# Re-ordering the first-to-second batch hand-over of the FFN block: PE interleave, ScalarE and VectorE order, and the ordering of `xn_full` reuse

A Trainium2 kernel in raw Bass, reviewed for correctness before it was run.

## The reference

~~~python
import numpy as np
import jax
import jax.numpy as jnp
def _softmax(x, axis=-1):
    return jax.nn.softmax(x, axis=axis)
def _gelu(x):
    return jax.nn.gelu(x, approximate=True)
def _silu(x):
    return jax.nn.silu(x)
def _sigmoid(x):
    return jax.nn.sigmoid(x)
def _layernorm(x, axis=-1, eps=1e-05):
    m = jnp.mean(x, axis=axis, keepdims=True)
    v = jnp.var(x, axis=axis, keepdims=True)
    return (x - m) / jnp.sqrt(v + eps)
def _scatter_add(tgt, idx, src, axis=0):
    return tgt.at[idx].add(src)
def _segment_sum(src, seg, n):
    return jax.ops.segment_sum(src, seg, n)
kernel_name = 'mk_recurrent_d1_jaxref_r4_b42087'
def setup_inputs(seed: int=0):
    np.random.seed(seed)
    _w = jnp.asarray
    def _L0_attn_setup():
        import jax, jax.numpy as jnp
        import numpy as np
        EMBED = 1024
        HEADS = 16
        HEAD_DIM = EMBED // HEADS
        ROT = 64
        B, S = (1, 512)
        MASK_VAL = -1000000000.0
        def _rotate_every_two(x):
            r = jnp.stack((x[..., 1::2], x[..., ::2]), axis=-1)
            return r.reshape(x.shape)
        def _fixed_pos_embedding(seq_len, rot_dim):
            inv_freq = 1.0 / 10000.0 ** (jnp.arange(0, rot_dim, 2, dtype=jnp.float32) / rot_dim)
            t = jnp.arange(seq_len, dtype=jnp.float32)
            sinusoid = jnp.einsum('i,j->ij', t, inv_freq)
            return (jnp.sin(sinusoid), jnp.cos(sinusoid))
        def _apply_rotary(x, sin, cos):
            sin = jnp.repeat(sin[None, :, None, :], 2, axis=3)
            cos = jnp.repeat(cos[None, :, None, :], 2, axis=3)
            return x * cos + _rotate_every_two(x) * sin
        key = jax.random.key(seed)
        ks = jax.random.split(key, 5)
        sc = 0.02
        return {'hidden_states': jax.random.normal(ks[0], (B, S, EMBED), jnp.float32), 'Wq': jax.random.normal(ks[1], (EMBED, EMBED), jnp.float32) * sc, 'Wk': jax.random.normal(ks[2], (EMBED, EMBED), jnp.float32) * sc, 'Wv': jax.random.normal(ks[3], (EMBED, EMBED), jnp.float32) * sc, 'Wo': jax.random.normal(ks[4], (EMBED, EMBED), jnp.float32) * sc}
    _L0_attn_in = _L0_attn_setup()
    def _L0_ffn_setup():
        import jax, jax.numpy as jnp
        import numpy as np
        @jax.custom_vjp
        def ste_sign(w):
            return jnp.sign(w)
        def _ste_fwd(w):
            return (jnp.sign(w), w)
        def _ste_bwd(w, g):
            mask = ((w > -1) & (w < 1)).astype(g.dtype)
            return (g * mask,)
        ste_sign.defvjp(_ste_fwd, _ste_bwd)
        key = jax.random.key(seed)
        k = jax.random.split(key, 6)
        B, S, H, O, E = (4, 512, 1024, 1024, 8)
        return {'x': jax.random.normal(k[0], (B, S, H), dtype=jnp.float32), 'weight': jax.random.normal(k[1], (O, H), dtype=jnp.float32) * 0.02, 'bias': jax.random.normal(k[2], (O,), dtype=jnp.float32) * 0.02, 'gate_w': jax.random.normal(k[3], (E, H), dtype=jnp.float32) * 0.02, 'in_channel_scale': jax.random.normal(k[4], (E, H), dtype=jnp.float32), 'out_channel_scale': jax.random.normal(k[5], (E, O), dtype=jnp.float32)}
    _L0_ffn_in = _L0_ffn_setup()
    _d = {'L0_attn_hidden_states': _L0_attn_in['hidden_states'], 'L0_attn_Wq': _L0_attn_in['Wq'], 'L0_attn_Wk': _L0_attn_in['Wk'], 'L0_attn_Wv': _L0_attn_in['Wv'], 'L0_attn_Wo': _L0_attn_in['Wo'], 'L0_ffn_weight': _L0_ffn_in['weight'], 'L0_ffn_bias': _L0_ffn_in['bias'], 'L0_ffn_gate_w': _L0_ffn_in['gate_w'], 'L0_ffn_in_channel_scale': _L0_ffn_in['in_channel_scale'], 'L0_ffn_out_channel_scale': _L0_ffn_in['out_channel_scale']}
    _x0 = _d['L0_attn_hidden_states']
    _d['L0_attn_hidden_states'] = jax.random.normal(jax.random.fold_in(jax.random.key(seed), 1), (4, 512, 1024), dtype=_x0.dtype)
    del _x0
    return _d
def reference(L0_attn_hidden_states, L0_attn_Wq, L0_attn_Wk, L0_attn_Wv, L0_attn_Wo, L0_ffn_weight, L0_ffn_bias, L0_ffn_gate_w, L0_ffn_in_channel_scale, L0_ffn_out_channel_scale):
    def _L0_attn_ref(hidden_states, Wq, Wk, Wv, Wo):
        import jax, jax.numpy as jnp
        import numpy as np
        EMBED = 1024
        HEADS = 16
        HEAD_DIM = EMBED // HEADS
        ROT = 64
        B, S = (1, 512)
        MASK_VAL = -1000000000.0
        def _rotate_every_two(x):
            r = jnp.stack((x[..., 1::2], x[..., ::2]), axis=-1)
            return r.reshape(x.shape)
        def _fixed_pos_embedding(seq_len, rot_dim):
            inv_freq = 1.0 / 10000.0 ** (jnp.arange(0, rot_dim, 2, dtype=jnp.float32) / rot_dim)
            t = jnp.arange(seq_len, dtype=jnp.float32)
            sinusoid = jnp.einsum('i,j->ij', t, inv_freq)
            return (jnp.sin(sinusoid), jnp.cos(sinusoid))
        def _apply_rotary(x, sin, cos):
            sin = jnp.repeat(sin[None, :, None, :], 2, axis=3)
            cos = jnp.repeat(cos[None, :, None, :], 2, axis=3)
            return x * cos + _rotate_every_two(x) * sin
        b, s, e = hidden_states.shape
        q = (hidden_states @ Wq).reshape(b, s, HEADS, HEAD_DIM)
        k = (hidden_states @ Wk).reshape(b, s, HEADS, HEAD_DIM)
        v = (hidden_states @ Wv).reshape(b, s, HEADS, HEAD_DIM)
        sin, cos = _fixed_pos_embedding(s, ROT)
        q = jnp.concatenate([_apply_rotary(q[..., :ROT], sin, cos), q[..., ROT:]], axis=-1)
        k = jnp.concatenate([_apply_rotary(k[..., :ROT], sin, cos), k[..., ROT:]], axis=-1)
        q = q.transpose(0, 2, 1, 3)
        k = k.transpose(0, 2, 1, 3)
        v = v.transpose(0, 2, 1, 3)
        logits = jnp.einsum('bhqd,bhkd->bhqk', q, k)
        causal = jnp.tril(jnp.ones((s, s), dtype=bool))[None, None]
        logits = jnp.where(causal, logits, MASK_VAL)
        logits = logits / jnp.sqrt(jnp.float32(HEAD_DIM))
        attn = jax.nn.softmax(logits, axis=-1)
        out = jnp.einsum('bhqk,bhkd->bhqd', attn, v)
        out = out.transpose(0, 2, 1, 3).reshape(b, s, e)
        return out @ Wo
    def _L0_ffn_ref(x, weight, bias, gate_w, in_channel_scale, out_channel_scale):
        import jax, jax.numpy as jnp
        import numpy as np
        @jax.custom_vjp
        def ste_sign(w):
            return jnp.sign(w)
        def _ste_fwd(w):
            return (jnp.sign(w), w)
        def _ste_bwd(w, g):
            mask = ((w > -1) & (w < 1)).astype(g.dtype)
            return (g * mask,)
        ste_sign.defvjp(_ste_fwd, _ste_bwd)
        B, S, H = x.shape
        xf = x.reshape(-1, H)
        router_logits = xf @ gate_w.T
        routing = jax.nn.softmax(router_logits.astype(jnp.float32), axis=1).astype(x.dtype)
        in_scale = routing @ in_channel_scale
        out_scale = routing @ out_channel_scale
        wb = ste_sign(weight)
        out = xf * in_scale @ wb.T * out_scale + bias
        return out.reshape(B, S, -1)
    x = L0_attn_hidden_states
    xn = _layernorm(x, axis=-1)
    s = _L0_attn_ref(xn, L0_attn_Wq, L0_attn_Wk, L0_attn_Wv, L0_attn_Wo)
    g = _silu(_L0_ffn_ref(xn, L0_ffn_weight, L0_ffn_bias, L0_ffn_gate_w, L0_ffn_in_channel_scale, L0_ffn_out_channel_scale))
    x = x + s * g
    return x
_drawn_inputs = setup_inputs
def setup_inputs(seed=0):
    import zlib
    import numpy as np
    out = dict(_drawn_inputs(seed))
    spreads = {}
    factors = {'L0_ffn_bias': 64.0}
    for name, (base, spread) in spreads.items():
        noise = np.random.default_rng([zlib.crc32(name.encode()), seed]).standard_normal(out[name].shape)
        drawn = base * np.exp(spread * noise) if base else spread * noise
        out[name] = jnp.asarray(drawn.astype(out[name].dtype))
    for name, factor in factors.items():
        out[name] = (out[name] * factor).astype(out[name].dtype)
    return out
~~~

## The kernel before

This version passed the check below.

Parts that the change does not touch are left out, as marked.

~~~python
from contextlib import ExitStack
import concourse.bass as bass
from concourse import mybir
F32 = mybir.dt.float32
F32R = mybir.dt.float32r
ALU = mybir.AluOpType
ACT = mybir.ActivationFunctionType
AX = mybir.AxisListType
P = 128
BATCH, SEQ, EMBED = 4, 512, 1024
KT = EMBED // P
QT = SEQ // P
HEADS, HEAD_DIM = 16, 64
PAIRS = HEADS // 2
EXPERTS = 8
HALF = EMBED // 2
LN_EPS = 1e-5
STEPS = 2 * 2 * PAIRS
WARM = (22, 6, 2, 7, 2)
MASK = -1.0e9 / 8.0
FAR = 3.0e38
PHI, PLO = 0, 1
SCORE_BANKS = (((3, 0),), ((2, 0), (0, 384)), ((1, 0),))
PT_BANKS = (((0, 0),), ((1, 0), (3, 384)), ((2, 0),))
PT_WIDTH = (512, 512, 256)
P_COL = {3: 0, 2: 512, 0: 896, 1: 1024}
PT_COL = {0: 0, 1: 512, 3: 896, 2: 1024}
# ... lines 28 to 34 left out
STRIP = 32
ROUNDS = tuple((j, 0, QT) for j in range(BATCH))
def round_of(tile):
    return tile // QT
def ffn_block(nc, block, io, keep, xn, xn_store, z_store):
    with ExitStack() as ctx:
        def sb(name, shape, dt):
            return ctx.enter_context(nc.sbuf_tensor(name, shape, dt))
        def psum(name, shape, dt=F32):
            return ctx.enter_context(nc.psum_tensor(name, shape, dt))
        sem = keep["sem"]
        x_tiles, xn_full, xs_full = keep["x_tiles"], keep["xn_full"], keep["xs_full"]
        X_SLOT = (0, 1, 2, 5, 3, 4, 0, 1, 2, 5, 3, 4, 0, 1, 2, 5)
# ... lines 48 to 69 left out
        X_BANKS = {1: 1, 2: 0}
# ... lines 71 to 81 left out
        ON_DVE = KT - 2
        xs_dve_high, xs_dve_low = sem("ff_xs_dve_high"), sem("ff_xs_dve_low")
        x_tr, x_full, x_lo = sem("ff_x_tr"), sem("ff_x_full"), sem("ff_x_lo")
        first_hi, first_lo = sem("ff_first_hi"), sem("ff_first_lo")
        xn_out = [sem(f"ff_xn_out{i}") for i in range(2)]
# ... lines 87 to 93 left out
        ALL_SCALED = KT * len(ROUNDS)
# ... lines 95 to 106 left out
        def xs_buffer(r, k):
            if r == 0 and k % 4 >= 2:
                return z[:, 1, (k % 2) * SEQ:(k % 2 + 1) * SEQ]
            return xs_full[:, k % 2, :]
        def low_count(n, b):
            return 2 * (n - QT) + b + 1
        def tokens(r):
# ... lines 114 to 117 left out
        def _(sp):
# ... lines 119 to 126 left out
            def load_table(c):
                sp.dma_start(chan_rows[:, c, :], (io["in_scale"], io["out_scale"])[c]).then_inc(chan_in_sem[c], 16)
            def store_xn(j):
                if j == 0:
                    sp.wait_ge(first_lo, QT)
                else:
                    sp.wait_ge(x_lo, 8 * j)
                sp.dma_start(xn_store[j, :, 0, :, :], raw(xn[j][PHI][:])).then_inc(xn_out[j], 16)
                sp.dma_start(xn_store[j, :, 1, :, :], raw(xn[j][PLO][:])).then_inc(xn_out[j], 16)
# ... lines 136 to 181 left out
        def _(pe):
            def x_transposes(n):
                pe.wait_ge(normed, n + 1)
                for b in range(2):
                    if n == 3:
                        pe.wait_ge(x_full, b + 1)
                    elif QT <= n <= 2 * QT:
                        pe.wait_ge(x_full, 2 * (n - 1) + b + 1)
                    elif n > 2 * QT:
                        pe.wait_ge(x_lo, low_count(n - 1, b))
                    if n >= QT and n % QT == 0:
                        pe.wait_ge(scaled, KT * (n // QT))
# ... lines 194 to 218 left out
            def route_transposes(r):
# ... lines 220 to 222 left out
                last.then_inc(route_tr, 1)
            def in_scale(r, k):
                toks = tokens(r)
                if k == 0:
                    pe.wait_ge(route_sb, r + 1)
                    pe.wait_ge(x_full, 2 * tiles_in(r))
                    if r >= 2:
                        pe.wait_ge(x_lo, low_count(tiles_in(r) - 1, 1))
                if KT * r + k >= 2:
                    pe.wait_ge(scaled, KT * r + k - 1)
                pe.matmul(tr_ps[:, k % 2, :, :].rearrange("p a b -> p (a b)")[:, 0:toks.stop - toks.start],
                          keep["chan_in"][:, k * P:(k + 1) * P], route_t[:, ROUNDS[r][0] % 2, toks],
                          start=True, stop=True).then_inc(sc_mm, 1)
            def ffn(n, ks):
                j, t = divmod(n, QT)
                r = round_of(n)
                tok = slice(t * P, (t + 1) * P)
                for k in ks:
                    if k == 0 and n == 1:
                        pe.wait_ge(x_full, 4)
                    elif k == 0:
                        pe.wait_ge(z_mul, n - 1)
                    if k % 4 == 0:
# ... lines 246 to 248 left out
                        pe.matmul(osc_ps[:], route_t[:, j % 2, tok], keep["chan_out"][:, h * HALF:(h + 1) * HALF],
                                  start=True, stop=True).then_inc(osc_mm, 1)
                    if t == ROUNDS[r][1]:
                        wait_xs_low(pe, r, k)
                    for part in (xs_hi, xs_lo):
                        for o in range(2):
                            last = pe.matmul(z_ps[n % 2][:, o, :], part[:, k, tok],
                                             keep["sign_t"][:, k, o * HALF:(o + 1) * HALF],
                                             start=(k == 0 and part is xs_hi), stop=(k == KT - 1 and part is xs_lo))
                    if t == QT - 1 and k < KT - 1:
                        last.then_inc(xs_free, 1)
                if ks[-1] == KT - 1:
                    last.then_inc(z_mm, 1)
            def first_part(k, part):
                for o in range(2):
                    last = pe.matmul(z_ps[0][:, o, :], part[:, k, 0:P], keep["sign_t"][:, k, o * HALF:(o + 1) * HALF],
                                     start=(k == 0 and part is xs_hi), stop=(k == KT - 1 and part is xs_lo))
                return last
            def first_tile():
                pe.wait_ge(x_full, 6)
                for k in range(KT + 1):
                    if k % 4 == 0 and k < KT:
                        h = k // 4
                        if h == 1:
                            pe.wait_ge(osc_sb, 1)
                        pe.matmul(osc_ps[:], route_t[:, 0, 0:P], keep["chan_out"][:, h * HALF:(h + 1) * HALF],
                                  start=True, stop=True).then_inc(osc_mm, 1)
                    if k < KT:
                        wait_xs_high(pe, 0, k)
                        pe.wait_ge(signed, k + 1)
                        first_part(k, xs_hi)
                    if k + 3 < KT:
                        in_scale(0, k + 3)
                    if k >= 1:
                        wait_xs_low(pe, 0, k - 1)
                        last = first_part(k - 1, xs_lo)
                last.then_inc(z_mm, 1)
            pe.wait_ge(ident_copies, 1)
            warm(WARM[0])
            x_transposes(0)
            x_transposes(1)
            pe.wait_ge(gate_in, 16)
            gate(0, (0, 1))
            warm(WARM[1])
            x_transposes(2)
            x_transposes(3)
            gate(0, (2, 3))
            warm(WARM[2])
            gate_transposes(0)
            warm(WARM[3])
            route_transposes(0)
            warm(WARM[4])
            pe.wait_ge(chan_lo, 1)
            for k in range(3):
                in_scale(0, k)
            pe.wait_ge(chan_lo, 2)
            first_tile()
            for j in range(BATCH):
                more = j + 1 < BATCH
                m = QT * (j + 1)
                if j >= 1:
                    for k in range(4):
                        in_scale(j, k + 4)
                        ffn(QT * j, (k,))
                    ffn(QT * j, range(4, 6))
                    if more:
                        x_transposes(m)
                    ffn(QT * j, range(6, KT))
                if j == 0:
                    ffn(1, range(4))
                    x_transposes(4)
                    ffn(1, range(4, 7))
                    x_transposes(5)
                    ffn(1, range(7, KT))
                    ffn(2, range(4))
                    x_transposes(6)
                    ffn(2, range(4, 5))
                    x_transposes(7)
                    ffn(2, range(5, 7))
                    gate(1)
                    ffn(2, range(7, KT))
                    ffn(3, range(2))
                    gate_transposes(1)
                    ffn(3, range(2, 5))
                    route_transposes(1)
                    ffn(3, range(5, 6))
                    for k in range(6, KT):
                        ffn(3, (k,))
                        in_scale(1, k - 6)
                    for k in range(2, 4):
                        in_scale(1, k)
                else:
                    ffn(QT * j + 1, range(2))
                    if more:
                        x_transposes(m + 1)
                    ffn(QT * j + 1, range(2, 7))
                    if more:
                        x_transposes(m + 2)
                    ffn(QT * j + 1, range(7, KT))
                    ffn(QT * j + 2, range(2))
                    if more:
                        x_transposes(m + 3)
                    ffn(QT * j + 2, range(2, 5))
                    if more:
                        gate(j + 1)
                    ffn(QT * j + 2, range(5, 7))
                    if more:
                        gate_transposes(j + 1)
                    ffn(QT * j + 2, range(7, KT))
                    ffn(QT * j + 3, range(4))
                    if more:
                        route_transposes(j + 1)
                    for k in range(4, KT):
                        ffn(QT * j + 3, (k,))
                        if more:
                            in_scale(j + 1, k - 4)
        @block.scalar
        def _(act):
            def sign(t):
                act.wait_ge(w_in[t], 16)
                act.activation(keep["sign_t"][:, t, :], weight_row(t), ACT.Sign).then_inc(signed, 1)
            def ln_root(i, count):
                act.wait_ge(ln_var, i + 1)
                act.activation(ln[:, 1, 0:count], ln[:, 0, 0:count], ACT.Sqrt).then_inc(ln_sqrt, 1)
            def x_high(n):
                j, t = divmod(n, QT)
                tok = slice(t * P, (t + 1) * P)
                if j == 1 and t == 0:
                    act.wait_ge(signed, KT)
                if j >= 2 and t == 0:
                    act.wait_ge(xn_out[j % 2], 32)
                    act.wait_ge(gate_mm, j - 1)
                for b in range(2):
                    ks = slice(4 * b, 4 * b + 4)
                    act.wait_ge(x_tr, 2 * n + b + 1)
                    act.activation(xn[j % 2][PHI][:, ks, tok], x_bank(n, b), ACT.Copy)
                    if j >= 1 and t == 0:
                        act.wait_ge(scaled, KT * j)
                    if j == 1:
                        act.wait_ge(first_lo, t + 1)
                    act.activation(xn_full[:, ks, tok], x_bank(n, b), ACT.Copy).then_inc(x_full, 1)
            def x_copy(n):
                tok = slice(n * P, (n + 1) * P)
                for b in range(2):
                    act.wait_ge(x_tr, 2 * n + b + 1)
                    act.activation(xn_full[:, 4 * b:4 * b + 4, tok], x_bank(n, b), ACT.Copy).then_inc(x_full, 1)
            def first_high(n):
                tok = slice(n * P, (n + 1) * P)
                act.wait_ge(x_full, 2 * n + 2)
                act.activation(xn[0][PHI][:, :, tok], xn_full[:, :, tok], ACT.Copy).then_inc(first_hi, 1)
            def gate_copy(r):
                act.wait_ge(gate_mm, r + 1)
                act.activation(logit_t[:], small_ps[:], ACT.Copy).then_inc(gate_sb, 1)
            def chan_high(c):
                act.wait_ge(chan_in_sem[c], 16)
                act.activation(keep[("chan_in", "chan_out")[c]][:], chan_rows[:, c, :], ACT.Copy).then_inc(chan_hi, 1)
            def route_exp(r):
                count = ROUNDS[r][2] - ROUNDS[r][1]
                act.wait_ge(shifted, r + 1)
                act.activation(route_e[:, 0:count, :], route[:, 0:count, :], ACT.Exp).then_inc(expd, 1)
            def exp_table():
                act.activation(route_e[0:1, 0, 0:1], ln[0:1, 1, 0:1], ACT.Exp)
            def route_copy(r):
                toks = tokens(r)
                act.wait_ge(route_tr, r + 1)
                act.activation(route_t[:, ROUNDS[r][0] % 2, toks], small_ps[:, 0:toks.stop - toks.start], ACT.Copy)\
                   .then_inc(route_sb, 1)
            def xs_high(r, ks):
                j, toks = ROUNDS[r][0], tokens(r)
                for k in ks:
                    act.wait_ge(scaled, KT * r + k + 1)
                    if j >= 1:
                        if k < KT - 1:
                            act.wait_ge(xs_free, (KT - 1) * (j - 1) + k + 1)
                        else:
                            act.wait_ge(z_mm, QT * j)
                    act.activation(xs_hi[:, k, toks], xs_buffer(r, k)[:, toks], ACT.Copy).then_inc(xs_h, 1)
            def out_scale(n, h):
                act.wait_ge(osc_mm, 2 * n + h + 1)
                if n >= 1 and h == 0:
                    act.wait_ge(z_mul, n)
                act.activation(out_sc[:, h, :], osc_ps[:], ACT.Copy).then_inc(osc_sb, 1)
            ln_root(0, 2)
            x_copy(0)
            x_copy(1)
            ln_root(1, 2)
            sign(0)
            chan_high(0)
            x_copy(2)
            x_copy(3)
            exp_table()
            gate_copy(0)
            sign(1)
            route_exp(0)
            chan_high(1)
            route_copy(0)
            sign(2)
            xs_high(0, range(2))
            sign(3)
            xs_high(0, range(2, 3))
            sign(4)
            xs_high(0, range(3, 4))
            sign(5)
            xs_high(0, range(4, 5))
            out_scale(0, 0)
            sign(6)
            sign(7)
            xs_high(0, range(5, ON_DVE))
            out_scale(0, 1)
            ln_root(2, 2)
            first_high(2)
            first_high(3)
            out_scale(1, 0)
            x_high(4)
            out_scale(1, 1)
            x_high(5)
            ln_root(3, 2)
            out_scale(2, 0)
            x_high(6)
            out_scale(2, 1)
            x_high(7)
            exp_table()
            gate_copy(1)
            out_scale(3, 0)
            route_exp(1)
            route_copy(1)
            out_scale(3, 1)
            xs_high(1, range(4))
            ln_root(4, 2)
            for j in range(1, BATCH):
                more = j + 1 < BATCH
                n = QT * j
                m = n + QT
                out_scale(n, 0)
                xs_high(j, range(4, KT))
                out_scale(n, 1)
                if not more:
                    act.wait_ge(scaled, ALL_SCALED)
                    act.wait_ge(x_tr, 2 * BATCH * QT)
                    for w in range(3):
                        act.wait_ge(keep["w_in"][w], 16)
                        act.activation(keep["w_hi"][w][:].rearrange("p k n -> p (k n)"), w_rows[:, w, :], ACT.Copy)\
                           .then_inc(keep["w_high"], 1)
                if more:
                    x_high(m)
                if more:
                    ln_root(2 * j + 3, 2)
                out_scale(n + 1, 0)
                if more:
                    x_high(m + 1)
                out_scale(n + 1, 1)
                if more:
                    x_high(m + 2)
                out_scale(n + 2, 0)
                if more:
                    x_high(m + 3)
                if m + 4 < BATCH * QT:
                    ln_root(2 * j + 4, 2)
                if more:
                    gate_copy(j + 1)
                out_scale(n + 2, 1)
                if more:
                    route_exp(j + 1)
                out_scale(n + 3, 0)
                if more:
                    route_copy(j + 1)
                out_scale(n + 3, 1)
                if more:
                    xs_high(j + 1, range(4))
        @block.vector
        def _(dve):
            chain = [0]
            roots = [0]
            def then(ins):
                chain[0] += 1
                ins.then_inc(ln_a, 1)
                dve.wait_ge(ln_a, chain[0])
            def ln_tile(n, t, halves=range(2)):
                slot = X_SLOT[n + t]
                dve.wait_ge(x_in[slot], 16 * X_SLOT[:n + t + 1].count(slot))
                for h in halves:
                    last = dve.bn_stats(stats[:, t, h, :], x_tile[n + t][:, h * HALF:(h + 1) * HALF])
                return last
            def ln_moments(last, count):
                then(last)
                for t in range(count):
                    last = dve.bn_aggr(moments[:, t, :], stats[:, t, :, :])
                then(last)
                dve.tensor_scalar(ln[:, 0, 0:count], moments[:, 0:count, 1], LN_EPS, None, ALU.add).then_inc(ln_var, 1)
            def ln_stats(n, count):
                for t in range(count):
                    last = ln_tile(n, t)
                ln_moments(last, count)
            def ln_inverse(count):
                roots[0] += 1
                dve.wait_ge(ln_sqrt, roots[0])
                then(dve.reciprocal(ln[:, 2, 0:count], ln[:, 1, 0:count]))
                then(dve.tensor_tensor(ln[:, 3, 0:count], ln[:, 2, 0:count], ln[:, 2, 0:count], ALU.mult))
                then(dve.tensor_tensor(ln[:, 4, 0:count], ln[:, 3, 0:count], ln[:, 0, 0:count], ALU.mult))
                then(dve.tensor_scalar(ln[:, 5, 0:count], ln[:, 4, 0:count], -0.5, 1.5, ALU.mult, ALU.add))
                then(dve.tensor_tensor(ln[:, 6, 0:count], ln[:, 2, 0:count], ln[:, 5, 0:count], ALU.mult))
            def ln_apply(n, t):
                dve.tensor_scalar(x_tile[n + t], x_tile[n + t], moments[:, t, 0:1], ln[:, 6, t:t + 1],
                                  ALU.subtract, ALU.mult).then_inc(normed, 1)
            def ln_finish(n, count):
                ln_inverse(count)
                for t in range(count):
                    ln_apply(n, t)
            def layer_norm(n):
                ln_stats(n, 2)
                ln_finish(n, 2)
            def x_low(n):
                j, t = divmod(n, QT)
                tok = slice(t * P, (t + 1) * P)
                for b in range(2):
# ... lines 564 to 566 left out
                    dve.tensor_tensor(xn[j % 2][PLO][:, ks, tok], whole, raw(xn[j % 2][PHI][:, ks, tok]),
                                      ALU.subtract).then_inc(x_lo, 1)
            def first_high(n):
                tok = slice(n * P, (n + 1) * P)
# ... lines 571 to 579 left out
                count = ROUNDS[r][2] - ROUNDS[r][1]
                rt, re, rm = route[:, 0:count, :], route_e[:, 0:count, :], route_m[:, :, 0:count]
                wide = [P, count, EXPERTS]
                dve.wait_ge(gate_tr, r + 1)
                terms = small_ps[:].rearrange("p (t c e) -> p t e c", t=QT, e=STRIP)[:, 0:count, 0:EXPERTS]
                then(dve.tensor_reduce(rt, terms, AX.X, ALU.add))
                then(dve.tensor_reduce(rm[:, 0, :], rt, AX.X, ALU.max))
                dve.tensor_tensor(rt, rt, rm[:, 0, :].unsqueeze(2).to_broadcast(wide), ALU.subtract).then_inc(shifted, 1)
                dve.wait_ge(expd, r + 1)
                then(dve.tensor_reduce(rm[:, 1, :], re, AX.X, ALU.add))
                then(dve.reciprocal(rm[:, 2, :], rm[:, 1, :]))
                then(dve.tensor_tensor(rt, re, rm[:, 2, :].unsqueeze(2).to_broadcast(wide), ALU.mult))
                if r >= 1:
                    dve.wait_ge(route_tr, r)
                else:
                    dve.wait_ge(route_zero, 1)
                dve.tensor_copy(route4[:, 0:count, 0:EXPERTS], rt)
                then(dve.tensor_copy(route4[:, 0:count, 64:64 + EXPERTS], rt))
                for c in (32, 96):
                    dve.tensor_tensor(route4[:, 0:count, c:c + EXPERTS], rt, raw(route4[:, 0:count, 0:EXPERTS]),
                                      ALU.subtract).then_inc(route_ok, 1)
            def scale(r, ks):
                toks = tokens(r)
                for k in ks:
                    dve.wait_ge(sc_mm, KT * r + k + 1)
                    if r == 0 and k >= 4:
                        wait_xs_low(dve, 0, k - 4)
                    elif r >= 1:
                        wait_xs_low(dve, r, k - 2) if k >= 2 else wait_xs_low(dve, r - 1, KT + k - 2)
                    dve.tensor_tensor(xs_buffer(r, k)[:, toks],
                                      tr_ps[:, k % 2, :, :].rearrange("p a b -> p (a b)")[:, 0:toks.stop - toks.start],
                                      xn_full[:, k, toks], ALU.mult).then_inc(scaled, 1)
            def split_chunk(k):
                dve.wait_ge(scaled, k + 1)
                dve.tensor_copy(xs_hi[:, k, :], xs_buffer(0, k)).then_inc(xs_dve_high, 1)
                dve.wait_ge(xs_dve_high, k - ON_DVE + 1)
                dve.tensor_tensor(xs_lo[:, k, :], xs_buffer(0, k), raw(xs_hi[:, k, :]), ALU.subtract).then_inc(xs_dve_low, 1)
            def chan_low(c):
                table = keep[("chan_in", "chan_out")[c]]
                dve.wait_ge(chan_hi, c + 1)
                dve.tensor_tensor(table[64:P, :], chan_rows[64:P, c, :], raw(table[64:P, :]), ALU.subtract).then_inc(chan_lo, 1)
            def z_scale(n):
                dve.wait_ge(z_mm, n + 1)
                dve.wait_ge(osc_sb, 2 * n + 2)
                if n >= 2:
                    dve.wait_ge(z_out[n % 2], 16 * (n // 2))
                dve.tensor_tensor(z[:, n % 2, :].rearrange("p (a b) -> p a b", a=2), z_ps[n % 2][:], out_sc[:],
                                  ALU.mult).then_inc(z_mul, 1)
            dve.wait_ge(idents, 2)
            dve.tensor_copy(keep["ident_r"][:], keep["ident"][:]).then_inc(ident_copies, 1)
            layer_norm(0)
            layer_norm(2)
            chan_low(0)
            first_high(0)
            first_low(0)
            first_high(1)
            router(0)
            chan_low(1)
            scale(0, range(3))
            ln_tile(4, 0, (0,))
            scale(0, range(3, 4))
            ln_tile(4, 0, (1,))
            scale(0, range(4, 5))
            ln_tile(4, 1, (0,))
            scale(0, range(5, 6))
            ln_moments(ln_tile(4, 1, (1,)), 2)
            scale(0, range(6, KT))
            for k in range(ON_DVE, KT):
                split_chunk(k)
            first_low(1)
            ln_finish(4, 2)
            z_scale(0)
            ln_stats(6, 2)
            ln_finish(6, 2)
            first_low(2)
            z_scale(1)
            first_low(3)
            x_low(4)
            x_low(5)
            z_scale(2)
            router(1)
            scale(1, range(4))
            x_low(6)
            x_low(7)
            ln_stats(8, 2)
            z_scale(3)
            for j in range(1, BATCH):
                more = j + 1 < BATCH
                n = QT * j
                m = n + QT
                scale(j, range(4, KT))
                if j == 1:
                    ln_finish(m, 2)
                if more:
                    ln_stats(m + 2, 2)
                    x_low(m)
                z_scale(n)
                if more:
                    ln_finish(m + 2, 2)
                    x_low(m + 1)
                z_scale(n + 1)
                if more:
                    x_low(m + 2)
                    x_low(m + 3)
                if m + 4 < BATCH * QT:
                    layer_norm(m + 4)
                if more:
                    router(j + 1)
                z_scale(n + 2)
                if more:
                    scale(j + 1, range(4))
                z_scale(n + 3)
        @block.gpsimd
        def _(pool):
            def xs_low(r, ks):
                toks = tokens(r)
                for k in ks:
                    wait_xs_high(pool, r, k)
                    pool.tensor_tensor(xs_lo[:, k, toks], xs_buffer(r, k)[:, toks], raw(xs_hi[:, k, toks]), ALU.subtract)\
                        .then_inc(xs_l[k % 2], 1)
            def z_bias(n):
                pool.wait_ge(z_mul, n + 1)
                pool.tensor_tensor(z[:, n % 2, :], z[:, n % 2, :], keep["bias"][:], ALU.add).then_inc(z_add, 1)
            pool.memset(keep["ident"][:], 0.0).then_inc(idents, 1)
            pool.wait_ge(idents, 1)
            pool.affine_select(out=keep["ident"][:], in_=keep["ident"][:], compare_op=ALU.not_equal, fill=1.0,
                               base=0, pattern=[[-1, P]], channel_multiplier=1).then_inc(idents, 1)
            pool.memset(raw(route4[:]), 0.0).then_inc(route_zero, 1)
            pool.wait_ge(idents, 2)
            pool.wait_ge(route_zero, 1)
            xs_low(0, range(ON_DVE))
            pool.wait_ge(bias_in, 16)
            z_bias(0)
            z_bias(1)
            z_bias(2)
            xs_low(1, range(4))
            for j in range(1, BATCH):
                n = QT * j
                xs_low(j, range(4, KT))
                z_bias(n - 1)
                for t in range(3):
                    z_bias(n + t)
                    if j == BATCH - 1:
                        pool.wait_ge(keep["w_high"], t + 1)
                        pool.tensor_tensor(keep["w_lo"][t][:].rearrange("p k n -> p (k n)"), w_rows[:, t, :],
                                           raw(keep["w_hi"][t][:]).rearrange("p k n -> p (k n)"), ALU.subtract)\
                            .then_inc(keep["w_ready"][t], 1)
                if j + 1 < BATCH:
                    xs_low(j + 1, range(4))
                else:
                    z_bias(n + 3)
def attention_block(nc, block, io, keep, xn, xn_store, z_store, att_store, out):
    with ExitStack() as ctx:
        def sb(name, shape, dt):
            return ctx.enter_context(nc.sbuf_tensor(name, shape, dt))
        def psum(name, shape):
            return ctx.enter_context(nc.psum_tensor(name, shape, F32))
        sem = keep["sem"]
        w_raw = [keep["w_stage"][:, m, :].rearrange("p (k n) -> p k n", k=KT) for m in range(3)]
        w_hi, w_lo = keep["w_hi"], keep["w_lo"]
        rope = keep["rope"]
        turning = sb("at_turning", [P, 2, 2, SEQ], F32)
        swapped = [turning[:, 0, c, :] for c in range(2)]
        turned = [turning[:, 1, c, :] for c in range(2)]
        with ExitStack() as loop_only:
            def lsb(name, shape, dt):
                return loop_only.enter_context(nc.sbuf_tensor(name, shape, dt))
# ... lines 747 to 810 left out
        WO_ON_DVE = (3, 5, 7)
        TILES = BATCH * QT
        PLAIN = 4
        ROUNDS_W = (TILES - PLAIN) // 2
        A11, S1, S2, S4, S3, A12, A22 = range(7)
        T1, T2, T3, T4 = range(4)
        SUM_ORDER = (S1, S2, S4, S3)
        HIGH_ORDER = ((A11, A12, A22, S1, S2, S4, S3), (A11, S1, S2, S4, S3, A12, A22))
# ... lines 819 to 858 left out
        def _(sp):
# ... lines 860 to 893 left out
            def load_att(n):
# ... lines 895 to 898 left out
                if n >= PLAIN + 4:
                    q = (n - PLAIN) // 2 - 2
                    sp.wait_ge(att_sums, 4 * (q + 1))
                    wait_row_low(sp, q, (2, 3)[n % 2])
                elif n >= PLAIN + 2:
                    sp.wait_ge(y_out[0], 16 * (n - PLAIN - 1))
                elif n >= PLAIN:
                    sp.wait_ge(att_split_dve, n - PLAIN + 1)
                elif n >= 2:
                    sp.wait_ge(att_split, n - 1)
                tok = slice((n % QT) * P, (n % QT + 1) * P)
# ... lines 910 to 918 left out
            def load_x(n):
                if n == 2:
                    wait_wo(sp, 5)
                elif n == 3:
                    sp.wait_ge(y_out[1], 16)
                elif n in (PLAIN, PLAIN + 1):
                    sp.wait_ge(sum_low_dve, 4 * QT)
                elif n >= PLAIN + 2 and n % 2 == 0:
                    sp.wait_ge(y_out[0], 16 * (n // 2))
                elif n >= PLAIN + 2:
                    sp.wait_ge(y_out[1], 16 * (n // 2 - 1))
                sp.dma_start(x_tile(n), io["x"][tile_rows(n), :]).then_inc(x_in[x_place(n)], 16)
# ... lines 931 to 933 left out
            def load_rows(k):
                if k == 0:
                    sp.wait_ge(qk_ready, 2 * STEPS)
                    sp.wait_ge(v_tr, STEPS)
                    sp.wait_ge(scored, 6 * STEPS - 6)
                elif k == 1:
                    wait_wo(sp, 6)
                    wait_wo(sp, 7)
# ... lines 942 to 1014 left out
        def _(pe):
            def project(i, s, b, m, ks=range(KT)):
                bank = (0, 1, 0)[m]
                if ks[0] == 0:
# ... lines 1019 to 1022 left out
                    if m == 2:
                        pe.wait_ge(rot_read, 2 * s + 1)
                    elif later(s, 1):
                        pe.wait_ge((v_copied, v_ready)[m], s)
                hi, lo = xn[b]
# ... lines 1028 to 1053 left out
            def prob_transposes(n, h, uses):
                if uses[0] == 0:
                    pe.wait_ge(normed, n + 1)
                for u in uses:
                    tiles = PT_BANKS[u]
                    if u == 2:
                        pe.wait_ge(pt_ready, 3 * n + 1)
                    elif later(n, 1):
                        pe.wait_ge(pt_ready, 3 * n - (0, 1)[u])
                    for kt, col in tiles:
# ... lines 1064 to 1160 left out
            def strassen(q):
                a, b, c = banks[q % 2]
                if q == 0:
                    pe.wait_ge(merged, 2 * STEPS)
                elif q == 1:
                    pe.wait_ge(y_mul, 2 * PLAIN)
                else:
# ... lines 1168 to 1193 left out
        def _(act):
# ... lines 1195 to 1341 left out
            def op_hi(q, op):
                if q >= 1:
                    act.wait_ge(product_done, 7 * (q - 1) + op + 1)
                elif op in (S1, S2):
                    act.wait_ge(y_mm, PLAIN - 1)
                elif op in (S3, S4):
                    act.wait_ge(y_mm, PLAIN)
                elif op == A22:
                    act.wait_ge(att_out[1], 16 * 2 * PAIRS)
                if op in (A11, A12, A22):
# ... lines 1352 to 1410 left out
        def _(dve):
# ... lines 1412 to 1572 left out
            def block_out(q, which, p, o, last):
# ... lines 1574 to 1583 left out
                if last:
                    ins.then_inc(y_add, 1)
                elif q == ROUNDS_W - 1:
                    ins.then_inc(half_add, 1)
            def block_21(q):
# ... lines 1589 to 1738 left out
def build(nc, x, wq, wk, wv, wo, weight_t, bias, gate_t, in_scale, out_scale, rope, out):
    io = {"x": x.rearrange("b s e -> (b s) e"), "wq": wq, "wk": wk, "wv": wv, "wo": wo, "weight_t": weight_t, "bias": bias,
          "gate_t": gate_t, "in_scale": in_scale, "out_scale": out_scale, "rope": rope}
    xn_store = nc.dram_tensor("xn_store", (2, P, 2, KT, SEQ), F32, kind="Internal").ap()
    z_store = nc.dram_tensor("z_store", (BATCH * SEQ, EMBED), F32, kind="Internal").ap()
    att_store = nc.dram_tensor("att_store", (STEPS, P, SEQ), F32, kind="Internal").ap()
    with ExitStack() as whole:
        def sb(ctx, name, shape, dt):
            return ctx.enter_context(nc.sbuf_tensor(name, shape, dt))
        def sem(name):
            return whole.enter_context(nc.semaphore(name))
# ... lines 1750 to 1776 left out
_INS = ['L0_attn_hidden_states', 'L0_attn_Wq', 'L0_attn_Wk', 'L0_attn_Wv', 'L0_attn_Wo', 'L0_ffn_weight', 'L0_ffn_bias',
        'L0_ffn_gate_w', 'L0_ffn_in_channel_scale', 'L0_ffn_out_channel_scale']
def rope_table():
# ... lines 1780 to 1782 left out
    angle = np.tile(np.repeat(angle, 2, axis=0), (2, 1))
    cos, sin = np.cos(angle).astype(np.float32), np.sin(angle).astype(np.float32)
    return np.stack([cos * np.float32(0.125), sin * np.float32(0.125), cos, sin]).astype(np.float32)
def laid_out(name, array):
    import numpy as np
    if name == 'L0_ffn_weight':
        array = np.transpose(array)
    elif name == 'L0_ffn_gate_w':
        rows = np.zeros((P, KT, STRIP), array.dtype)
        rows[:, :, 0:EXPERTS] = np.transpose(np.reshape(array, (EXPERTS, KT, P)), (2, 1, 0))
        array = rows.reshape(P, KT * STRIP)
    elif name in ('L0_ffn_in_channel_scale', 'L0_ffn_out_channel_scale'):
        rows = np.zeros((4, 32, EMBED), array.dtype)
        rows[:, 0:EXPERTS, :] = array
        array = rows.reshape(P, EMBED)
    return np.ascontiguousarray(array)
def kernel(**inputs):
# ... lines 1800 to 1805 left out
    for name in _INS:
        a = laid_out(name, inputs[name])
        arrays[f"in_{name}_dram"] = a
        args.append(nc.dram_tensor(f"in_{name}_dram", a.shape, _mybir.dt.from_np(a.dtype), kind="ExternalInput").ap())
    rope = rope_table()
    arrays["in_rope_dram"] = rope
    args.append(nc.dram_tensor("in_rope_dram", rope.shape, _mybir.dt.float32, kind="ExternalInput").ap())
    args.append(nc.dram_tensor("out_0_dram", (BATCH, SEQ, EMBED), _mybir.dt.float32, kind="ExternalOutput").ap())
# ... lines 1814 to 1817 left out
~~~

## The change

The change tightens the hand-over from batch 0 to batch 1 in the hand-synchronised FFN block. Transposes, gate and routing work move earlier among the PE matmuls, and `in_scale(1, 0..3)` is spread over the last four chunks of `ffn(3)`. LayerNorm of tiles 8 and 9 runs complete before the second routing, so its square root is done before the Exp table is brought in. `x_low(5)` and `x_low(7)` move later on VectorE, and a new `x_lo` wait in `x_high` protects `xn_full` from being overwritten for batch 2 while batch 1's low parts are still being formed.

~~~diff
--- before.py
+++ after.py
@@ -319,25 +319,21 @@
                     x_transposes(4)
                     ffn(1, range(4, 7))
                     x_transposes(5)
                     ffn(1, range(7, KT))
-                    ffn(2, range(4))
+                    ffn(2, range(1))
                     x_transposes(6)
-                    ffn(2, range(4, 5))
+                    ffn(2, range(1, 3))
                     x_transposes(7)
-                    ffn(2, range(5, 7))
+                    ffn(2, range(3, 6))
                     gate(1)
-                    ffn(2, range(7, KT))
-                    ffn(3, range(2))
+                    ffn(2, range(6, KT))
                     gate_transposes(1)
-                    ffn(3, range(2, 5))
+                    ffn(3, range(4))
                     route_transposes(1)
-                    ffn(3, range(5, 6))
-                    for k in range(6, KT):
+                    for k in range(4, KT):
                         ffn(3, (k,))
-                        in_scale(1, k - 6)
-                    for k in range(2, 4):
-                        in_scale(1, k)
+                        in_scale(1, k - 4)
                 else:
                     ffn(QT * j + 1, range(2))
                     if more:
                         x_transposes(m + 1)
@@ -385,8 +381,10 @@
                     if j >= 1 and t == 0:
                         act.wait_ge(scaled, KT * j)
                     if j == 1:
                         act.wait_ge(first_lo, t + 1)
+                    elif j == 2:
+                        act.wait_ge(x_lo, low_count(QT + t, 1))
                     act.activation(xn_full[:, ks, tok], x_bank(n, b), ACT.Copy).then_inc(x_full, 1)
             def x_copy(n):
                 tok = slice(n * P, (n + 1) * P)
                 for b in range(2):
@@ -460,22 +458,22 @@
             first_high(3)
             out_scale(1, 0)
             x_high(4)
             out_scale(1, 1)
+            ln_root(3, 2)
             x_high(5)
-            ln_root(3, 2)
             out_scale(2, 0)
             x_high(6)
+            x_high(7)
             out_scale(2, 1)
-            x_high(7)
+            ln_root(4, 2)
             exp_table()
             gate_copy(1)
             out_scale(3, 0)
             route_exp(1)
             route_copy(1)
             out_scale(3, 1)
             xs_high(1, range(4))
-            ln_root(4, 2)
             for j in range(1, BATCH):
                 more = j + 1 < BATCH
                 n = QT * j
                 m = n + QT
@@ -650,27 +648,26 @@
             ln_finish(4, 2)
             z_scale(0)
             ln_stats(6, 2)
             ln_finish(6, 2)
+            z_scale(1)
             first_low(2)
-            z_scale(1)
             first_low(3)
+            layer_norm(8)
             x_low(4)
-            x_low(5)
             z_scale(2)
             router(1)
+            x_low(5)
             scale(1, range(4))
             x_low(6)
-            x_low(7)
-            ln_stats(8, 2)
             z_scale(3)
             for j in range(1, BATCH):
                 more = j + 1 < BATCH
                 n = QT * j
                 m = n + QT
                 scale(j, range(4, KT))
                 if j == 1:
-                    ln_finish(m, 2)
+                    x_low(7)
                 if more:
                     ln_stats(m + 2, 2)
                     x_low(m)
                 z_scale(n)
~~~

## The check

The check is the build for the chip, then a run in the instruction-level simulator with its race detector on. The run must end, and the outputs must be finite and agree with the reference within bounds. The ways it can end:

A. it passes
B. a data race: two accesses to the same memory (SBUF, PSUM or DRAM) that nothing orders, a PSUM bank conflict among them
C. a semaphore race: a wait that different increments can meet, or an increment or clear that is not ordered with a wait and can change what the wait sees
D. deadlock or hang: instructions wait on each other for ever, whether the build finds the cycle, the simulator stops, or the run times out
E. NaN or inf turns up in an output or on the way
F. wrong values: finite, but they differ from the reference by more than the check allows
G. a read of memory that was never written or still holds another tile's data, or an access out of bounds
H. the build refuses the kernel: no space, an operand or instruction that the hardware rules do not allow, or a check of the builder such as low-precision accumulation
I. the chip stops the program with an error

## The review, before the run

**`xn_full` reuse.** `x_transposes(5..8)` wait on `x_full` and not on `x_lo`, so `x_low(4..7)` must read `xn_full`, not the PSUM bank.
- Formerly `wait_ge(scaled, 16)` in `x_high(8)` covered all four, because VectorE ran them before `scale(1, 4..7)`. `x_low(7)` now follows that scale.
- The new wait is `low_count(QT + t, 1)` = 2t+2, that is 2, 4, 6, 8. `x_low` still runs in order 4, 5, 6, 7 with two increments each. Each overwritten token slice is covered. Safe.
- Batch 3 needs no such wait, since `x_transposes(n > 8)` and `in_scale(r >= 2)` hold the bank until `x_lo`.

**LayerNorm counts.** `ln_root(0..7)` pairs with eight `ln_var` increments and eight `ln_inverse` calls. The fifth of each is now `layer_norm(8)`, and removing `ln_finish(m, 2)` balances it. `X_SLOT` gives tiles 8 and 9 slots 2 and 5, each at its second load.

**Deadlock trace.**
- `ln_finish(6)` needs `ln_root(3)`, after `out_scale(1, 1)`. That needs `osc_mm` 4 from `ffn(1, 4)` and nothing later on VectorE.
- `z_scale(1)` needs `ffn(1)` whole, hence `x_transposes(5)` and `x_high(4)` with `first_lo` 1. Safe.
- `x_high(6)` and `x_high(7)` need `first_lo` 3 and 4, both before `layer_norm(8)`.
- `layer_norm(8)` waits for `ln_root(4)`, behind `x_high(7)` and `out_scale(2, 1)`. The PE reaches `ffn(2, 4)` after `x_transposes(7)`, matching the new ScalarE order.
- `out_scale(3, 0)` needs `z_mul` 3, and `z_scale(2)` precedes `router(1)`.
- `in_scale(1, 2)` needs `scaled` 9. `scale(1, 0)` needs only `sc_mm` 9 and round 0's low part. `xs_high(1, 0)` needs `xs_free` 1 from `ffn(3, 0)`, already issued.
- The SP order is not shown. A hang remains possible if tile 8's load sits behind the store of z tile 2, or `store_xn(1)` sits ahead of the store of z tile 1. Neither is likely.

**PSUM banks.** `in_scale(1, 0)` waits for `x_full` 16, so `x_high(7)` has read the transposes. `x_transposes(8)` waits for `scaled` 16. `z_ps` reuse still follows `z_mul`. Safe.

**Least trusted place: ScalarE's `ln_root(4, 2)` directly followed by `exp_table()`.**
- `ln_root` writes `ln[:, 1, 0:count]` and increments `ln_sqrt`. `exp_table` reads `ln[0:1, 1, 0:1]` with no wait at all. This is a read-after-write on one engine with nothing between the two instructions.
- Both earlier calls were ordered through other engines. After `ln_root(1, 2)` came `x_copy(2)`, whose `x_tr` wait follows `normed`, which follows VectorE's `ln_sqrt` wait. After `ln_root(3, 2)` came `x_high(6)` and `x_high(7)`, with the same chain. `ln_root(4)` itself used to come well after `exp_table()`.
- The new order cuts that chain. The last ScalarE wait before the read is `ln_var` 5, which precedes the Sqrt and says nothing of its completion.
- The kernel treats program order as insufficient elsewhere. `then()` makes VectorE wait on its own `ln_a`. `split_chunk` waits on `scaled` and `xs_dve_high`. ScalarE's `first_high` waits on ScalarE's own `x_full`.
- The Trainium skill, "VectorE: DVE Perf Modes", reports stale same-engine reads without a semaphore, including a ScalarE accumulator output used by the next op.
- The value read is a dummy, so the output would stay right. A race detector that follows completion would still flag the pair.

**Numerics and shapes.** No operand, dtype or start/stop flag changes. The accumulation order inside `ffn` is unchanged.

Chances: A 27%, B 57%, C 2%, D 9%, E 1%, F 1%, G 1%, H 1%, I 1%.

Forecast: B

## The result

The version failed with a data race.

~~~text
RaceCondition: Single-core race (core 0)
READ(ff_ln) without proper synchronization with prior op WRITE(ff_ln) which is Activation instruction #57, but this READ is only synchronized with Activation instructions through #51.
Prior Instruction I-1277 : ACT Activation wait:S[ff_ln_var]>=5 out=[dt.float32@ff_ln_set+3:[[21, 128], [1, 2]]] in=[dt.float32@ff_ln_set:[[21, 128], [1, 2]], 0, 1, 0] func=ActivationFunctionType.Sqrt  update:S[ff_ln_sqrt]++1
Current Instruction I-1278 : ACT Activation out=[dt.float32@ff_route_e_set:[[32, 1], [1, 1]]] in=[dt.float32@ff_ln_set+3:[[21, 1], [1, 1]], 0, 1, 0] func=ActivationFunctionType.Exp 
~~~

## The repair

A later version passed the same check. Against the failing version:

~~~diff
--- before.py
+++ after.py
@@ -398,19 +398,20 @@
                 act.wait_ge(gate_mm, r + 1)
                 act.activation(logit_t[:], small_ps[:], ACT.Copy).then_inc(gate_sb, 1)
             def chan_high(c):
                 act.wait_ge(chan_in_sem[c], 16)
                 act.activation(keep[("chan_in", "chan_out")[c]][:], chan_rows[:, c, :], ACT.Copy).then_inc(chan_hi, 1)
             def route_exp(r):
                 count = ROUNDS[r][2] - ROUNDS[r][1]
                 act.wait_ge(shifted, r + 1)
                 act.activation(route_e[:, 0:count, :], route[:, 0:count, :], ACT.Exp).then_inc(expd, 1)
-            def exp_table():
+            def exp_table(roots):
+                act.wait_ge(ln_sqrt, roots)
                 act.activation(route_e[0:1, 0, 0:1], ln[0:1, 1, 0:1], ACT.Exp)
             def route_copy(r):
                 toks = tokens(r)
                 act.wait_ge(route_tr, r + 1)
                 act.activation(route_t[:, ROUNDS[r][0] % 2, toks], small_ps[:, 0:toks.stop - toks.start], ACT.Copy)\
                    .then_inc(route_sb, 1)
             def xs_high(r, ks):
                 j, toks = ROUNDS[r][0], tokens(r)
                 for k in ks:
@@ -428,19 +429,19 @@
                 act.activation(out_sc[:, h, :], osc_ps[:], ACT.Copy).then_inc(osc_sb, 1)
             ln_root(0, 2)
             x_copy(0)
             x_copy(1)
             ln_root(1, 2)
             sign(0)
             chan_high(0)
             x_copy(2)
             x_copy(3)
-            exp_table()
+            exp_table(2)
             gate_copy(0)
             sign(1)
             route_exp(0)
             chan_high(1)
             route_copy(0)
             sign(2)
             xs_high(0, range(2))
             sign(3)
             xs_high(0, range(2, 3))
@@ -460,19 +461,19 @@
             x_high(4)
             out_scale(1, 1)
             ln_root(3, 2)
             x_high(5)
             out_scale(2, 0)
             x_high(6)
             x_high(7)
             out_scale(2, 1)
             ln_root(4, 2)
-            exp_table()
+            exp_table(5)
             gate_copy(1)
             out_scale(3, 0)
             route_exp(1)
             route_copy(1)
             out_scale(3, 1)
             xs_high(1, range(4))
             for j in range(1, BATCH):
                 more = j + 1 < BATCH
                 n = QT * j
~~~

## Why

**The fault.** On ScalarE the change puts `ln_root(4, 2)` directly in front of `exp_table()`. `ln_root` writes `ln[:, 1, 0:count]` with Sqrt. `exp_table` reads `ln[0:1, 1, 0:1]` and, in the failing version, has no wait. The pair is a read after a write on one engine, and the checker does not accept program order alone.

**The instruction numbers.** Counting ScalarE activations from 1 in code order gives these positions:
- `exp_table()` first runs as #13, and `route_copy(0)` is #18.
- `ON_DVE` is 8 - 2 = 6, so `xs_high(0, range(5, ON_DVE))` is one instruction, #31.
- `ln_root(2, 2)` is #33, `x_high(4)` is #37 to #40, and `ln_root(3, 2)` is #42.
- `x_high(5)` is #43 to #46, `out_scale(2, 0)` is #47, and `x_high(6)` is #48 to #51.
- `x_high(7)` is #52 to #55, `out_scale(2, 1)` is #56, and `ln_root(4, 2)` is #57.

The message names #57 as the write, with wait `ff_ln_var` >= 5, which fits `ln_root(4, 2)`.

**Why only #51 is known.** ScalarE learns of its own completions only through a wait or an explicit drain, and it has no drain before this read. `out_scale(2, 1)` waits for `osc_mm` 2·2 + 1 + 1 = 6. The PE gives that in `ffn(2, range(3, 6))`, after `x_transposes(7)`, which waited for `x_full` 2·6 + 1 + 1 = 14. The four `x_copy` calls give 8, and `x_high(4)`, `x_high(5)` and `x_high(6)` bring it to 14. The fourteenth increment is the last instruction of `x_high(6)`, #51. The wait in `ln_root(4, 2)` holds before its Sqrt starts, so it cannot cover that Sqrt.

**Why the earlier order passed.** The old second `exp_table()` followed `ln_root(3, 2)`, `x_high(6)` and `x_high(7)`. `x_high(6)` waits for `x_tr`, `x_transposes(6)` for `normed` 7, and the `ln_apply` behind that stands after `ln_inverse`, which waited for `ln_sqrt` 4. That chain proved the Sqrt complete without any wait in `exp_table`. `ln_root(4, 2)` came after the read. The first call has the same chain through `x_copy(2)`.

**The repair.** The lines `def exp_table(roots):` and `act.wait_ge(ln_sqrt, roots)`, with the call `exp_table(5)`, remove the fault. Each `ln_root` adds one to `ln_sqrt` on completion, so 5 means that `ln_root(0)` to `ln_root(4)` are done. This is a true ordering of the read after the write, not a way round the checker. It cannot deadlock, since the fifth Sqrt is earlier in the same stream.

`exp_table(2)` only adapts the first call to the new parameter. By the chain above, that read was already ordered.

The repair leaves the PE interleave, the moved `x_low` and `layer_norm` calls and the `elif j == 2` wait in place. None of them had to change: the repaired version passes with them.

**Not settled.** The runs do not show whether the `elif j == 2` wait was needed. They also do not show whether moving `ln_root(4, 2)` alone behind `exp_table()` would pass (not run).

## On a chip

By the code it would do no harm to the output: the Exp writes only `route_e[0:1, 0, 0:1]`, which `route_exp` overwrites before `expd` lets VectorE read it. A stale read itself is plausible, since the Trainium skill's "VectorE: DVE Perf Modes" reports such reads for back-to-back DVE ops and for one ScalarE accumulator case. "ScalarE: Activation LUTs" puts a table load with a drain between functions of different sets such as Sqrt and Exp, but nothing shown says whether that drain makes the Sqrt's result visible.

## The review in hindsight

The review forecast the right letter and named the exact pair of lines. The deciding step was to ask what had ordered `exp_table`'s unguarded read before: "The new order cuts that chain. The last ScalarE wait before the read is `ln_var` 5, which precedes the Sqrt and says nothing of its completion." The tool message says the same thing with numbers.

The review also judged correctly that the value read is a dummy, so the failure would be a race and not wrong values. It did not count the instructions, which would have given #57 for the write and #51 for the last known completion, but the argument did not depend on that. Its remaining worry, a hang through the SP order, is not borne out: the repaired version keeps the same order and ends. No real flaw shows.

## What to carry to other kernels

When instructions are moved in a hand-synchronised kernel, list every read that carries no wait of its own and find the chain through other engines that used to order it. Such a chain can run through instructions that have nothing to do with the read, and moving the producer next to the reader cuts it. Where an instruction reads what its neighbour on the same engine has just written, look for a wait on the producer's own completion semaphore, even when the value read is thrown away; a wait held by the producer covers only what came before it.
